# A change to a kernel

A Trainium2 kernel in raw Bass. Each change is traced through the code before it is run; then its result is given, and at the end why.

## The inputs

From the reference program:

~~~python
kernel_name = 'mk_dlrm_tower_d1_rec_r8_60fe41'
~~~

The reference program's inputs, by name, type and shape:

~~~text
dense_ctx: float32 [512, 16]
ids: int32 [512, 32]
tbl_0: float32 [12500, 64]
tbl_1: float32 [12500, 64]
tbl_2: float32 [12500, 64]
tbl_3: float32 [125000, 64]
tbl_4: float32 [1000, 64]
tbl_5: float32 [12500, 64]
tbl_6: float32 [1250, 64]
tbl_7: float32 [1000, 64]
tbl_8: float32 [1250, 64]
tbl_9: float32 [1250, 64]
tbl_10: float32 [12500, 64]
tbl_11: float32 [1000, 64]
tbl_12: float32 [1250, 64]
tbl_13: float32 [125000, 64]
tbl_14: float32 [125000, 64]
tbl_15: float32 [1000, 64]
tbl_16: float32 [1000, 64]
tbl_17: float32 [12500, 64]
tbl_18: float32 [12500, 64]
tbl_19: float32 [1000, 64]
tbl_20: float32 [12500, 64]
tbl_21: float32 [1000, 64]
tbl_22: float32 [1250, 64]
tbl_23: float32 [1000, 64]
tbl_24: float32 [1250, 64]
tbl_25: float32 [1250, 64]
tbl_26: float32 [1250, 64]
tbl_27: float32 [1000, 64]
tbl_28: float32 [1000, 64]
tbl_29: float32 [1250, 64]
tbl_30: float32 [1000, 64]
tbl_31: float32 [1000, 64]
W_top1: float32 [272, 512]
b_top1: float32 [512]
W_top2: float32 [512, 256]
b_top2: float32 [256]
W_top3: float32 [256, 1]
L0_rec_kernel: float32 [64, 496, 64]
L0_rec_W: float32 [256, 496]
L0_rec_b: float32 [256]
~~~

## The kernel

This version passes the check below.

~~~python
from contextlib import ExitStack
import concourse.bass as bass
from concourse import mybir
FIELDS, DIM = 32, 64
PAIRS = FIELDS * (FIELDS - 1) // 2
PAIR_SPLIT = 4
PBLOCK = PAIRS // PAIR_SPLIT
BATCH, ROWS = 512, 128
TILES = BATCH // ROWS
STEPS = TILES // 2
D1, CTX, H1, H2 = 256, 16, 512, 256
SPLIT_FROM = 20
PREPS = FIELDS // 2
WHOLE_PREPS = SPLIT_FROM // 2
SLOT_PREPS = (PREPS - WHOLE_PREPS) // 2
ACT_SHARE = 0.42
POOL_UNITS = (20, 23, 26, 29, 32, 35, 38, 41)
POOL_LEVELS = (32, 16, 8)
POOL_LAG = 5
KCHUNK = 32 * DIM
ROWS_LAG = 1
RAW_BUFFERS = 3
def first_column(j):
    return (j // 2) * (j // 2 - 1) * DIM if j % 2 == 0 else (j // 2) ** 2 * DIM
def first_split_column(j):
    return (j * (j - 1) - SPLIT_FROM * (SPLIT_FROM - 1)) // 2 * DIM
KCOLS = first_column(SPLIT_FROM + 1)
KCHUNKS = -(-KCOLS // KCHUNK)
SPLIT_COLS = first_split_column(FIELDS)
def cut_units():
    units = []
    for j in range(1, FIELDS):
        parts = 1 if j <= 16 else 2 if j < FIELDS - 2 else 3
        edges = [j * c // parts for c in range(parts + 1)]
        units += [(j, a, b - a) for a, b in zip(edges, edges[1:])]
    return units
UNITS_OF = cut_units()
UNITS = len(UNITS_OF)
SEED = 2 * UNITS
T_BUFFERS = 3
PRODUCT_BUFFERS = 6
assert UNITS % T_BUFFERS == 0 and UNITS % PRODUCT_BUFFERS == 0
TAIL_STAGES = 5
TAIL_AFTER = (14, 20, 26, 32, 38)
def act_pairs(u):
    return 0 if u in POOL_UNITS else max(1, round(UNITS_OF[u][2] * ACT_SHARE))
def sums_behind(u):
    own = [u - 1] if u > 1 and u - 1 not in POOL_UNITS else []
    pooled = [u - POOL_LAG] if u - POOL_LAG in POOL_UNITS else []
    return own + pooled + ([u] if u == UNITS - 1 else [])
DVE_ORDER = [v for u in range(UNITS) for v in sums_behind(u)]
ACT_ORDER = [u for u in range(UNITS) if u not in POOL_UNITS]
assert sorted(DVE_ORDER) == list(range(1, UNITS)) and POOL_LAG < PRODUCT_BUFFERS
def summed(order, u):
    if u < 0:
        return summed(order, u + UNITS) - len(order)
    while u >= 0 and u not in order:
        u -= 1
    return order.index(u) + 1 if u >= 0 else 0
def prep_begun_by(u):
    prep = UNITS_OF[u][0] // 2
    return prep if u == 0 or UNITS_OF[u - 1][0] // 2 != prep else None
def last_unit(prep):
    return max(u for u, (j, *_) in enumerate(UNITS_OF) if j // 2 <= prep)
def slot_free(prep):
    if prep in (0, 1):
        return last_unit(WHOLE_PREPS - 2 + prep) + 1 - UNITS
    if prep in (WHOLE_PREPS, WHOLE_PREPS + 1):
        return last_unit(PREPS - 2 + prep - WHOLE_PREPS) + 1 - UNITS
    return last_unit(prep - 2) + 1
SPLIT_BEFORE = {6 + 2 * (j - SPLIT_FROM): j for j in range(SPLIT_FROM, FIELDS)}
def build(nc, tables, ids, k_cols, k_twice, w_pairs, b_pairs, ctx_t, w1, b1, w2, b2, w3, y):
    f32, f32r, i32 = mybir.dt.float32, mybir.dt.float32r, mybir.dt.int32
    ALU, ACT, AX = mybir.AluOpType, mybir.ActivationFunctionType, mybir.AxisListType
    ctx = ExitStack()
    with ctx:
        def sb(name, shape, dt=f32):
            return ctx.enter_context(nc.sbuf_tensor(name, shape, dt))
        def sem(name):
            return ctx.enter_context(nc.semaphore(name))
        k_sb = sb("k_sb", [128, KCOLS])
        ids_sb = sb("ids_sb", [ROWS, TILES + 1, FIELDS], i32)
        rows_id = [sb(f"rows_id{h}", [ROWS, FIELDS], i32) for h in range(2)]
        emb = [sb(f"emb{h}", [ROWS, FIELDS * DIM]) for h in range(2)]
        emb_parts = [[sb(f"emb_parts{s}{p}", [128, 2, ROWS], f32r) for p in range(2)] for s in range(2)]
        k_raw = [sb(f"k_raw{r}", [128, (FIELDS - 1) * DIM]) for r in range(RAW_BUFFERS)]
        k_split = sb("k_split", [128, SPLIT_COLS], f32r)
        emb_t = [[sb(f"emb_t{s}{p}", [128, ROWS]) for p in range(2)] for s in range(2)]
        product = [sb(f"product{g}", [ROWS, 16, DIM]) for g in range(PRODUCT_BUFFERS)]
        pij = [sb(f"pij{h}", [ROWS, PAIRS]) for h in range(2)]
        pij_t = sb("pij_t", [PBLOCK, PAIR_SPLIT, ROWS])
        z_t = sb("z_t", [128, D1 // 128, ROWS])
        h1_t = sb("h1_t", [128, H1 // 128, ROWS])
        h2_t = sb("h2_t", [128, H2 // 128, ROWS])
        y_row = sb("y_row", [1, ROWS + BATCH])
        ident = sb("ident", [128, 128])
        w_pairs_sb = sb("w_pairs_sb", [PBLOCK, PAIR_SPLIT, D1])
        b_pairs_sb = sb("b_pairs_sb", [128, D1 // 128])
        ctx_sb = sb("ctx_sb", [CTX, ROWS + BATCH])
        w1z_sb = sb("w1z_sb", [128, D1 // 128, H1])
        w1c_sb = sb("w1c_sb", [CTX, H1])
        b1_sb = sb("b1_sb", [128, H1 // 128])
        w2_sb = sb("w2_sb", [128, H1 // 128, H2])
        b2_sb = sb("b2_sb", [128, H2 // 128])
        w3_sb = sb("w3_sb", [128, H2 // 128])
        t_ps = [ctx.enter_context(nc.psum_tensor(f"t_ps{p}", [ROWS, 16, DIM], f32))
                for p in range(T_BUFFERS)]
        emb_ps = ctx.enter_context(nc.psum_tensor("emb_ps", [128, 512], f32))
        tail_ps = ctx.enter_context(nc.psum_tensor("tail_ps", [128, 512], f32))
        ids_loaded = sem("ids_loaded")
        ids_copied = sem("ids_copied")
        gathered = [[sem(f"gathered{h}_{m}") for m in range(FIELDS // 2)] for h in range(2)]
        k_loaded = [sem(f"k_loaded{c}") for c in range(KCHUNKS)]
        raw_loaded = [sem(f"raw_loaded{r}") for r in range(RAW_BUFFERS)]
        k_hi_ready = sem("k_hi_ready")
        k_split_ready = sem("k_split_ready")
        emb_hi_ready = sem("emb_hi_ready")
        pool_added = sem("pool_added")
        weights_loaded = sem("weights_loaded")
        zeroed = sem("zeroed")
        ident_ready = sem("ident_ready")
        emb_in_psum = sem("emb_in_psum")
        emb_copied = sem("emb_copied")
        rows_doubled = [sem(f"rows_doubled{s}") for s in range(2)]
        t_ready = sem("t_ready")
        product_ready = sem("product_ready")
        act_summed = sem("act_summed")
        dve_summed = sem("dve_summed")
        tail_mm = sem("tail_mm")
        tail_out = sem("tail_out")
        y_stored = sem("y_stored")
        gathers_begun = sem("gathers_begun")
        WEIGHTS = [(w_pairs_sb[:, :, :], w_pairs), (b_pairs_sb[:, :], b_pairs),
                   (w1z_sb[:, :, :], w1[0:D1, :].rearrange("(c p) o -> p c o", p=128)),
                   (ctx_sb[:, :], ctx_t), (w1c_sb[:, :], w1[D1:D1 + CTX, :]), (b1_sb[:, :], b1),
                   (w2_sb[:, :, :], w2.rearrange("(c p) o -> p c o", p=128)),
                   (b2_sb[:, :], b2), (w3_sb[:, :], w3)]
        block = ctx.enter_context(nc.Block())
        @block.sync
        def _(sp):
            sp.dma_start(ids_sb[:, 0:TILES, :], ids.rearrange("(t b) f -> b t f", b=ROWS)).then_inc(ids_loaded, 16)
            for c in range(KCHUNKS):
                if c >= 1:
                    sp.wait_ge(gathered[0][c - 1], 32)
                cols = slice(c * KCHUNK, min((c + 1) * KCHUNK, KCOLS))
                sp.dma_start(k_sb[:, cols], k_cols[:, cols]).then_inc(k_loaded[c], 16)
            sp.wait_ge(gathered[0][FIELDS // 2 - 4], 32)
            for to, of in WEIGHTS:
                sp.dma_start(to, of).then_inc(weights_loaded, 16)
            with sp.Fori(0, STEPS) as step:
                for h in range(2):
                    for prep in range(WHOLE_PREPS, PREPS):
                        slot, before = prep % 2, (prep - WHOLE_PREPS) // 2
                        sp.wait_ge(emb_copied, SEED + (step * 2 + h) * PREPS + prep + 1)
                        for p in range(2):
                            own, other = slice(p * DIM, (p + 1) * DIM), slice((1 - p) * DIM, (2 - p) * DIM)
                            parts = emb_parts[slot][p]
                            sp.dma_start(parts[other, :, :].bitcast(f32), parts[own, :, :].bitcast(f32))\
                              .then_inc(rows_doubled[slot], 16)
            sp.wait_ge(tail_out, SEED + (TILES + 1) * TAIL_STAGES)
            sp.dma_start(y, y_row[:, ROWS:ROWS + BATCH]).then_inc(y_stored, 16)
            sp.wait_ge(y_stored, 16)
        @block.gpsimd
        def _(pool):
            pool.memset(ident[:, :], 0.0).then_inc(ident_ready, 1)
            pool.wait_ge(ident_ready, 1)
            pool.affine_select(out=ident[:, :], in_=ident[:, :], compare_op=ALU.not_equal, fill=1.0,
                               base=0, pattern=[[-1, 128]], channel_multiplier=1).then_inc(ident_ready, 1)
            pool.wait_ge(ids_loaded, 16)
            def begin_gathers(step, h):
                pool.wait_ge(product_ready, SEED + (step * 2 + h - 1) * UNITS)
                pool.tensor_copy(rows_id[h][:, :], ids_sb[:, bass.ds(step * 2 + h, 1), :]
                                 if not isinstance(step, int) else ids_sb[:, step * 2 + h, :])\
                    .then_inc(ids_copied, 1)
                pool.wait_ge(ids_copied, step * 2 + h + 1)
                pool.sem_inc(gathers_begun, 1)
            def gather(h, fields):
                for f in fields:
                    pool.indirect_dma_start(
                        emb[h][:, f * DIM:(f + 1) * DIM], None, tables[f],
                        bass.IndirectOffsetOnAxis(rows_id[h][:, f:f + 1], 0),
                    ).then_inc(gathered[h][f // 2], 16)
            def add_products(step, h, u):
                tile, n = step * 2 + h, UNITS_OF[u][2]
                pool.wait_ge(product_ready, SEED + tile * UNITS + u + 1)
                for c, left in enumerate(POOL_LEVELS):
                    begun = (tile * len(POOL_UNITS) + POOL_UNITS.index(u)) * len(POOL_LEVELS) + c
                    terms = product[u % PRODUCT_BUFFERS]
                    if c > 0:
                        pool.wait_ge(pool_added, begun)
                    pool.tensor_tensor(terms[:, 0:n, 0:left], terms[:, 0:n, 0:left],
                                       terms[:, 0:n, left:2 * left], ALU.add).then_inc(pool_added, 1)
            begin_gathers(0, 0)
            gather(0, range(FIELDS))
            share = FIELDS // len(POOL_UNITS)
            with pool.Fori(0, STEPS) as step:
                for h in range(2):
                    if h == 0:
                        begin_gathers(step, 1)
                        for c, u in enumerate(POOL_UNITS):
                            gather(1, range(c * share, (c + 1) * share))
                            add_products(step, h, u)
                    else:
                        with pool.If(step < STEPS - 1):
                            begin_gathers(step + 1, 0)
                        for c, u in enumerate(POOL_UNITS):
                            with pool.If(step < STEPS - 1):
                                gather(0, range(c * share, (c + 1) * share))
                            add_products(step, h, u)
        @block.tensor
        def _(pe):
            pe.wait_ge(ident_ready, 2)
            pe.wait_ge(zeroed, 5)
            def transpose_rows(step, h, prep):
                pe.wait_ge(emb_copied, SEED + (step * 2 + h) * PREPS + prep)
                pe.wait_ge(gathered[h][prep], (step + 1) * 32)
                rows = emb[h][:, 2 * prep * DIM:(2 * prep + 2) * DIM]
                pe.transpose(emb_ps[:, 0:ROWS], rows, ident[:, :]).then_inc(emb_in_psum, 1)
            def tail(tile, before, stage):
                pe.wait_ge(tail_out, SEED + tile * TAIL_STAGES + stage)
                if stage == 0:
                    pe.wait_ge(dve_summed, SEED + tile * len(DVE_ORDER))
                    pe.wait_ge(act_summed, SEED + tile * len(ACT_ORDER))
                    for c in range(PAIR_SPLIT):
                        done = pe.transpose(tail_ps[0:PBLOCK, c * ROWS:(c + 1) * ROWS],
                                            pij[before][:, c * PBLOCK:(c + 1) * PBLOCK], ident[:, :])
                if stage == 1:
                    pe.wait_ge(weights_loaded, 16 * len(WEIGHTS))
                    for o in range(D1 // 128):
                        for c in range(PAIR_SPLIT):
                            done = pe.matmul(tail_ps[:, o * ROWS:(o + 1) * ROWS],
                                             w_pairs_sb[:, c, o * 128:(o + 1) * 128], pij_t[:, c, :],
                                             start=c == 0, stop=c == PAIR_SPLIT - 1)
                if stage == 2:
                    for o in range(H1 // 128):
                        for c in range(D1 // 128):
                            pe.matmul(tail_ps[:, o * ROWS:(o + 1) * ROWS],
                                      w1z_sb[:, c, o * 128:(o + 1) * 128], z_t[:, c, :],
                                      start=c == 0, stop=False)
                        done = pe.matmul(tail_ps[:, o * ROWS:(o + 1) * ROWS],
                                         w1c_sb[:, o * 128:(o + 1) * 128],
                                         ctx_sb[:, bass.ds(tile * ROWS, ROWS)],
                                         start=False, stop=True)
                if stage == 3:
                    for o in range(H2 // 128):
                        for c in range(H1 // 128):
                            done = pe.matmul(tail_ps[:, o * ROWS:(o + 1) * ROWS],
                                             w2_sb[:, c, o * 128:(o + 1) * 128], h1_t[:, c, :],
                                             start=c == 0, stop=c == H1 // 128 - 1)
                if stage == 4:
                    for c in range(H2 // 128):
                        done = pe.matmul(tail_ps[0:1, 0:ROWS], w3_sb[:, c:c + 1], h2_t[:, c, :],
                                         start=c == 0, stop=c == H2 // 128 - 1)
                done.then_inc(tail_mm, 1)
            with pe.Fori(0, STEPS) as step:
                for h in range(2):
                    transpose_rows(step, h, 0)
                    for u, (j, i0, n) in enumerate(UNITS_OF):
                        prep = prep_begun_by(u)
                        if prep is not None:
                            if prep + 1 < PREPS:
                                transpose_rows(step, h, prep + 1)
                            if prep < WHOLE_PREPS:
                                pe.wait_ge(emb_copied, SEED + (step * 2 + h) * PREPS + prep + 1)
                            else:
                                doubled = (step * 2 + h) * SLOT_PREPS + (prep - WHOLE_PREPS) // 2 + 1
                                pe.wait_ge(rows_doubled[prep % 2], doubled * 32)
                        pe.wait_ge(product_ready, SEED + (step * 2 + h) * UNITS + u + 1 - T_BUFFERS)
                        banks = [(a, min(8, n - a)) for a in range(0, n, 8)]
                        if j < SPLIT_FROM:
                            at = first_column(j) + i0 * DIM
                            for c in range(at // KCHUNK, (at + n * DIM - 1) // KCHUNK + 1):
                                pe.wait_ge(k_loaded[c], 16)
                            for a, w in banks:
                                done = pe.matmul(t_ps[u % T_BUFFERS][:, a:a + w, :],
                                                 emb_t[j // 2 % 2][j % 2][:, :],
                                                 k_sb[:, at + a * DIM:at + (a + w) * DIM],
                                                 start=True, stop=True)
                        else:
                            at = first_split_column(j) + i0 * DIM
                            pe.wait_ge(k_split_ready, j - SPLIT_FROM + 1)
                            for part in range(2):
                                for a, w in banks:
                                    done = pe.matmul(t_ps[u % T_BUFFERS][:, a:a + w, :],
                                                     emb_parts[j // 2 % 2][j % 2][:, part, :],
                                                     k_split[:, at + a * DIM:at + (a + w) * DIM],
                                                     start=part == 0, stop=part == 1)
                        done.then_inc(t_ready, 1)
                        if u in TAIL_AFTER:
                            tail(step * 2 + h, 1 - h, TAIL_AFTER.index(u))
            for stage in range(TAIL_STAGES):
                tail(TILES, 1, stage)
        @block.vector
        def _(dve):
            for s in range(2):
                for p in range(2):
                    dve.memset(emb_t[s][p][(1 - p) * DIM:(2 - p) * DIM, :], 0.0).then_inc(zeroed, 1)
            dve.memset(pij[1][:, :], 0.0).then_inc(zeroed, 1)
            def sum_products(step, h, u):
                j, i0, n = UNITS_OF[u]
                tile, n = step * 2 + h, n - act_pairs(u)
                terms = product[u % PRODUCT_BUFFERS][:, 0:n, :]
                if u in POOL_UNITS:
                    done = (tile * len(POOL_UNITS) + POOL_UNITS.index(u) + 1) * len(POOL_LEVELS)
                    dve.wait_ge(pool_added, done)
                    terms = product[u % PRODUCT_BUFFERS][:, 0:n, 0:POOL_LEVELS[-1]]
                dve.wait_ge(product_ready, SEED + tile * UNITS + u + 1)
                q = j * (j - 1) // 2 + i0
                dve.tensor_reduce(pij[h][:, q:q + n], terms, AX.X, ALU.add).then_inc(dve_summed, 1)
            def split_kernel(j):
                c, at = j - SPLIT_FROM, first_split_column(j)
                dve.wait_ge(k_hi_ready, c + 1)
                low = k_split[DIM:2 * DIM, at:at + j * DIM]
                dve.tensor_tensor(low, k_raw[c % RAW_BUFFERS][DIM:2 * DIM, 0:j * DIM],
                                  low.bitcast(f32), ALU.subtract).then_inc(k_split_ready, 1)
            def split_rows(step, h, prep):
                dve.wait_ge(emb_hi_ready, (step * 2 + h) * (PREPS - WHOLE_PREPS) + prep - WHOLE_PREPS + 1)
                for p in range(2):
                    parts, own = emb_parts[prep % 2][p], slice(p * DIM, (p + 1) * DIM)
                    done = dve.tensor_tensor(parts[own, 1, :], emb_ps[own, 0:ROWS],
                                             parts[own, 0, :].bitcast(f32), ALU.subtract)
                done.then_inc(emb_copied, 1)
            with dve.Fori(0, STEPS) as step:
                for h in range(2):
                    dve.wait_ge(tail_mm, SEED + (step * 2 + h - 1) * TAIL_STAGES + 1)
                    for u, (j, i0, n) in enumerate(UNITS_OF):
                        if h == 0 and i0 == 0 and j - 1 in SPLIT_BEFORE:
                            with dve.If(step < 1):
                                split_kernel(SPLIT_BEFORE[j - 1])
                        tile, before = step * 2 + h, u - PRODUCT_BUFFERS
                        dve.wait_ge(t_ready, SEED + tile * UNITS + u + 1)
                        dve.wait_ge(act_summed, SEED + tile * len(ACT_ORDER) + summed(ACT_ORDER, before))
                        dve.wait_ge(dve_summed, SEED + tile * len(DVE_ORDER) + summed(DVE_ORDER, before))
                        dve.tensor_tensor(
                            product[u % PRODUCT_BUFFERS][:, 0:n, :], t_ps[u % T_BUFFERS][:, 0:n, :],
                            emb[h][:, i0 * DIM:(i0 + n) * DIM].rearrange("p (i e) -> p i e", e=DIM),
                            ALU.mult).then_inc(product_ready, 1)
                        prep = prep_begun_by(u - ROWS_LAG) if u >= ROWS_LAG else None
                        if prep is not None and WHOLE_PREPS <= prep + 1 < PREPS:
                            split_rows(step, h, prep + 1)
                        for v in sums_behind(u):
                            sum_products(step, h, v)
        @block.scalar
        def _(act):
            for s in (product_ready, act_summed, dve_summed, t_ready, emb_copied, tail_mm, tail_out):
                act.nop().then_inc(s, SEED)
            def copy_rows(step, h, prep):
                tile = step * 2 + h
                act.wait_ge(emb_in_psum, tile * PREPS + prep + 1)
                act.wait_ge(t_ready, SEED + tile * UNITS + slot_free(prep))
                for p in range(2):
                    own = slice(p * DIM, (p + 1) * DIM)
                    to = emb_t[prep % 2][p][own, :] if prep < WHOLE_PREPS else emb_parts[prep % 2][p][own, 0, :]
                    done = act.copy(to, emb_ps[own, 0:ROWS])
                done.then_inc(emb_copied if prep < WHOLE_PREPS else emb_hi_ready, 1)
            def load_raw(c):
                at, cols = first_split_column(SPLIT_FROM + c), (SPLIT_FROM + c) * DIM
                act.dma_start(k_raw[c % RAW_BUFFERS][:, 0:cols], k_twice[:, at:at + cols])\
                   .then_inc(raw_loaded[c % RAW_BUFFERS], 16)
            def split_kernel(j):
                c, at = j - SPLIT_FROM, first_split_column(j)
                act.wait_ge(raw_loaded[c % RAW_BUFFERS], 16 * (c // RAW_BUFFERS + 1))
                act.copy(k_split[:, at:at + j * DIM], k_raw[c % RAW_BUFFERS][:, 0:j * DIM]).then_inc(k_hi_ready, 1)
                if c >= 1 and j + RAW_BUFFERS - 1 < FIELDS:
                    act.wait_ge(k_split_ready, c)
                    load_raw(c + RAW_BUFFERS - 1)
            def sum_products(step, h, u):
                j, i0, n = UNITS_OF[u]
                act.wait_ge(product_ready, SEED + (step * 2 + h) * UNITS + u + 1)
                q = j * (j - 1) // 2 + i0
                for i in range(n - act_pairs(u), n):
                    terms = product[u % PRODUCT_BUFFERS][:, i, :]
                    done = act.activation(terms, terms, ACT.Copy, accum_out=pij[h][:, q + i:q + i + 1])
                done.then_inc(act_summed, 1)
            for c in range(RAW_BUFFERS):
                load_raw(c)
            def tail(tile, stage):
                act.wait_ge(tail_mm, SEED + tile * TAIL_STAGES + stage + 1)
                if stage == 0:
                    done = act.copy(pij_t[:, :, :].rearrange("q c b -> q (c b)"), tail_ps[0:PBLOCK, :])
                if stage == 1:
                    act.wait_ge(weights_loaded, 16 * len(WEIGHTS))
                    for o in range(D1 // 128):
                        done = act.activation(z_t[:, o, :], tail_ps[:, o * ROWS:(o + 1) * ROWS],
                                              ACT.Identity, bias=b_pairs_sb[:, o:o + 1])
                if stage == 2:
                    for o in range(H1 // 128):
                        done = act.activation(h1_t[:, o, :], tail_ps[:, o * ROWS:(o + 1) * ROWS],
                                              ACT.Relu, bias=b1_sb[:, o:o + 1])
                if stage == 3:
                    for o in range(H2 // 128):
                        done = act.activation(h2_t[:, o, :], tail_ps[:, o * ROWS:(o + 1) * ROWS],
                                              ACT.Relu, bias=b2_sb[:, o:o + 1])
                if stage == 4:
                    done = act.copy(y_row[:, bass.ds(tile * ROWS, ROWS)] if not isinstance(tile, int) else
                                    y_row[:, tile * ROWS:(tile + 1) * ROWS], tail_ps[0:1, 0:ROWS])
                done.then_inc(tail_out, 1)
            with act.Fori(0, STEPS) as step:
                for h in range(2):
                    copy_rows(step, h, 0)
                    for u, (j, i0, n) in enumerate(UNITS_OF):
                        prep = prep_begun_by(u)
                        if h == 0 and i0 == 0 and j in SPLIT_BEFORE:
                            with act.If(step < 1):
                                split_kernel(SPLIT_BEFORE[j])
                        if prep is not None and prep + 1 < PREPS:
                            copy_rows(step, h, prep + 1)
                        if u not in POOL_UNITS:
                            sum_products(step, h, u)
                        if u in TAIL_AFTER:
                            tail(step * 2 + h, TAIL_AFTER.index(u))
            for stage in range(TAIL_STAGES):
                tail(TILES, stage)
def kernel(dense_ctx, ids, W_top1, b_top1, W_top2, b_top2, W_top3, L0_rec_kernel, L0_rec_W, L0_rec_b,
           **tbl):
    import numpy as np
    import concourse.bacc as bacc
    from concourse.bass_utils import run_bass_kernel_spmd
    def columns(v):
        return np.ascontiguousarray(np.asarray(v).reshape(-1, 128).T)
    i, j = np.triu_indices(FIELDS, k=1)
    number = {(int(a), int(b)): p for p, (a, b) in enumerate(zip(i, j))}
    order = [number[a, b] for b in range(FIELDS) for a in range(b)]
    kern = np.asarray(L0_rec_kernel)[:, order, :].reshape(DIM, PAIRS * DIM)
    k_cols = np.zeros((128, KCOLS), kern.dtype)
    for f in range(1, SPLIT_FROM):
        at, q, half = first_column(f), f * (f - 1) // 2 * DIM, f % 2 * DIM
        k_cols[half:half + DIM, at:at + f * DIM] = kern[:, q:q + f * DIM]
    k_twice = np.concatenate([kern[:, SPLIT_FROM * (SPLIT_FROM - 1) // 2 * DIM:]] * 2)
    w_pairs = np.asarray(L0_rec_W)[:, order].T.reshape(PAIR_SPLIT, PBLOCK, D1).transpose(1, 0, 2)
    ctx_t = np.zeros((CTX, ROWS + BATCH), np.asarray(dense_ctx).dtype)
    ctx_t[:, ROWS:] = np.asarray(dense_ctx).T
    arrays = {f"tbl_{f}": np.asarray(tbl[f"tbl_{f}"]) for f in range(FIELDS)}
    arrays |= {
        "ids": np.asarray(ids), "k_cols": k_cols, "k_twice": k_twice, "w_pairs": np.ascontiguousarray(w_pairs),
        "b_pairs": columns(L0_rec_b), "ctx_t": ctx_t,
        "w1": np.asarray(W_top1), "b1": columns(b_top1), "w2": np.asarray(W_top2),
        "b2": columns(b_top2), "w3": columns(W_top3),
    }
    nc = bacc.Bacc("TRN2", target_bir_lowering=False, num_devices=1)
    given = {name: nc.dram_tensor(name, a.shape, mybir.dt.from_np(a.dtype), kind="ExternalInput").ap()
             for name, a in arrays.items()}
    y = nc.dram_tensor("y", (1, BATCH), mybir.dt.float32, kind="ExternalOutput").ap()
    tables = [given.pop(f"tbl_{f}") for f in range(FIELDS)]
    build(nc, tables, *given.values(), y)
    got = run_bass_kernel_spmd(nc, [arrays], core_ids=[0])
    return got.results[0]["y"].reshape(BATCH, 1)
~~~

## The check

Each version is built for the chip and then run in the instruction-level simulator with its race detector on. The run must end, and the outputs must be finite and agree with the reference within bounds. A version can fail by a data race, a semaphore race, a deadlock, NaN or inf, wrong values, a read of memory that it has not written, or a refusal by the build. The simulator fills memory that was never written with NaN and refuses most reads of bytes that still belong to an earlier tile.

## Change 1, to the kernel above

~~~diff
--- before.py
+++ after.py
@@ -9,12 +9,13 @@
 TILES = BATCH // ROWS
 STEPS = TILES // 2
 D1, CTX, H1, H2 = 256, 16, 512, 256
-SPLIT_FROM = 20
+SPLIT_FROM = 26
 PREPS = FIELDS // 2
 WHOLE_PREPS = SPLIT_FROM // 2
-SLOT_PREPS = (PREPS - WHOLE_PREPS) // 2
 ACT_SHARE = 0.42
-POOL_UNITS = (20, 23, 26, 29, 32, 35, 38, 41)
+POOL_UNITS = ()
+GATHERS = 4
+GATHER_AT = (0, 1, 2, 3, 4, 5, 6, 7)
 POOL_LEVELS = (32, 16, 8)
 POOL_LAG = 5
 KCHUNK = 32 * DIM
@@ -38,7 +39,7 @@
 UNITS = len(UNITS_OF)
 SEED = 2 * UNITS
 T_BUFFERS = 3
-PRODUCT_BUFFERS = 6
+PRODUCT_BUFFERS = 8
 assert UNITS % T_BUFFERS == 0 and UNITS % PRODUCT_BUFFERS == 0
 TAIL_STAGES = 5
 TAIL_AFTER = (14, 20, 26, 32, 38)
@@ -63,11 +64,13 @@
 def last_unit(prep):
     return max(u for u, (j, *_) in enumerate(UNITS_OF) if j // 2 <= prep)
 def slot_free(prep):
-    if prep in (0, 1):
-        return last_unit(WHOLE_PREPS - 2 + prep) + 1 - UNITS
-    if prep in (WHOLE_PREPS, WHOLE_PREPS + 1):
-        return last_unit(PREPS - 2 + prep - WHOLE_PREPS) + 1 - UNITS
-    return last_unit(prep - 2) + 1
+    whole = prep < WHOLE_PREPS
+    same = [p for p in (range(WHOLE_PREPS) if whole else range(WHOLE_PREPS, PREPS)) if p % 2 == prep % 2]
+    before = same.index(prep) - 1
+    return last_unit(same[before]) + 1 - (UNITS if before < 0 else 0)
+def doublings(tiles, prep):
+    same = [p for p in range(WHOLE_PREPS, PREPS) if p % 2 == prep % 2]
+    return tiles * len(same) + same.index(prep) + 1
 SPLIT_BEFORE = {6 + 2 * (j - SPLIT_FROM): j for j in range(SPLIT_FROM, FIELDS)}
 def build(nc, tables, ids, k_cols, k_twice, w_pairs, b_pairs, ctx_t, w1, b1, w2, b2, w3, y):
     f32, f32r, i32 = mybir.dt.float32, mybir.dt.float32r, mybir.dt.int32
@@ -150,7 +153,7 @@
             with sp.Fori(0, STEPS) as step:
                 for h in range(2):
                     for prep in range(WHOLE_PREPS, PREPS):
-                        slot, before = prep % 2, (prep - WHOLE_PREPS) // 2
+                        slot = prep % 2
                         sp.wait_ge(emb_copied, SEED + (step * 2 + h) * PREPS + prep + 1)
                         for p in range(2):
                             own, other = slice(p * DIM, (p + 1) * DIM), slice((1 - p) * DIM, (2 - p) * DIM)
@@ -192,20 +195,22 @@
                                        terms[:, 0:n, left:2 * left], ALU.add).then_inc(pool_added, 1)
             begin_gathers(0, 0)
             gather(0, range(FIELDS))
-            share = FIELDS // len(POOL_UNITS)
             with pool.Fori(0, STEPS) as step:
                 for h in range(2):
                     if h == 0:
                         begin_gathers(step, 1)
-                        for c, u in enumerate(POOL_UNITS):
-                            gather(1, range(c * share, (c + 1) * share))
-                            add_products(step, h, u)
                     else:
                         with pool.If(step < STEPS - 1):
                             begin_gathers(step + 1, 0)
-                        for c, u in enumerate(POOL_UNITS):
-                            with pool.If(step < STEPS - 1):
-                                gather(0, range(c * share, (c + 1) * share))
+                    for u in range(UNITS):
+                        if u in GATHER_AT:
+                            c = GATHER_AT.index(u) * GATHERS
+                            if h == 0:
+                                gather(1, range(c, c + GATHERS))
+                            else:
+                                with pool.If(step < STEPS - 1):
+                                    gather(0, range(c, c + GATHERS))
+                        if u in POOL_UNITS:
                             add_products(step, h, u)
         @block.tensor
         def _(pe):
@@ -263,8 +268,7 @@
                             if prep < WHOLE_PREPS:
                                 pe.wait_ge(emb_copied, SEED + (step * 2 + h) * PREPS + prep + 1)
                             else:
-                                doubled = (step * 2 + h) * SLOT_PREPS + (prep - WHOLE_PREPS) // 2 + 1
-                                pe.wait_ge(rows_doubled[prep % 2], doubled * 32)
+                                pe.wait_ge(rows_doubled[prep % 2], doublings(step * 2 + h, prep) * 32)
                         pe.wait_ge(product_ready, SEED + (step * 2 + h) * UNITS + u + 1 - T_BUFFERS)
                         banks = [(a, min(8, n - a)) for a in range(0, n, 8)]
                         if j < SPLIT_FROM:
~~~

### Trace

1. The diff, hunk by hunk.
 - Constants: `SPLIT_FROM` 20→26 resizes `k_sb` and `k_split`. `SLOT_PREPS` goes. `POOL_UNITS` is empty. `GATHERS` and `GATHER_AT` are new.
 - `PRODUCT_BUFFERS` 6→8: two more `product` buffers.
 - `slot_free` is rewritten and `doublings` is new: these set thresholds on `t_ready` and `rows_doubled`.
 - Sync: the unused `before` goes.
 - Pool: `share` goes; gathers are spread by `GATHER_AT`, and `add_products` never runs.
 - PE: the `rows_doubled` wait uses `doublings`.

2. Unit table. j=1..16 gives 16 units, j=17..29 gives 26, and j=30,31 give 6, so UNITS=48. 48%3=0 and 48%8=0, so the assert holds. Unit of j=24 is 30, j=26 is 34, j=28 is 38, j=30 is 42. WHOLE_PREPS=13, so the split preps are 13, 14, 15.

3. Space. `KCOLS` = first_column(27) = 169*64 = 10816 (was 6400), +17664 bytes per partition. `SPLIT_COLS` = (992-650)/2*64 = 10944 (was 19584), -34560 bytes. Two products add 8192. The net is -8704, so SBUF shrinks. PSUM is unchanged.

4. `k_sb` chunks. KCHUNKS = 6. Sync's waits are on `gathered[0][0..4]`. j=25 covers 9216..10816, ending in chunk 5, and PE waits on each chunk touched. The host loop `for f in range(1, SPLIT_FROM)` fills columns up to 10816, and `np.zeros` fills the rest. Could sync's `gathered[0][c-1], 32` be met by a second round of gathers? That round follows all tile-0 products, which need chunk 5, so sync has passed. The later wait on `gathered[0][12]` precedes the weights, which PE needs at u=20 of tile 0. No ambiguity remains.

5. Kernel split. `SPLIT_BEFORE` = {6:26, 8:27, 10:28, 12:29, 14:30, 16:31}. ACT splits at those j; DVE at j=7, 9, ..., 17, each with an i0==0 unit. Raw loads: c=0,1,2 first, then 3,4,5 from c=1,2,3 behind `act.wait_ge(k_split_ready, c)`, which frees buffer (c-1)%3. Is there a cycle? ACT at j=8 (c=1) needs the DVE split at the start of j=7; DVE needs only unit j=6, for which ACT has already copied its rows. PE first reads `k_split` at u=34, waiting for `j - SPLIT_FROM + 1`. It closes.

6. `slot_free` by hand.
 - prep 0: evens 0..12, before=-1 picks 12; last_unit(12)=33, so 34-48=-14. The previous user of slot 0 in `emb_t` is prep 12, as required.
 - prep 1: picks 11; last_unit 29, giving -18.
 - prep 2: last_unit(0)+1 = 1.
 - prep 13: list [13,15], picks 15: 48-48=0. All of the previous tile must be multiplied.
 - prep 14: list [14], picks itself: last_unit 41, giving -6.
 - prep 15: last_unit(13)+1 = 38.
 The odd number of split preps is exactly where the old formula would have named the wrong prep; the new one follows `prep % 2`, as do the `emb_t` and `emb_parts` indices.

7. `doublings`. Sync adds 32 per prep to `rows_doubled[prep % 2]`. Slot 1 receives preps 13 and 15, 64 per tile; slot 0 receives prep 14, 32 per tile. PE waits: tile 0 prep 13 → 32, prep 15 → 64, prep 14 → 32; tile 3 prep 15 → (3*2+2)*32 = 256, prep 14 → 128. These match the cumulative totals. Can increments for prep 15 fill the wait for 13? The Trainium skill's DMA page warns that two DMAs in flight on one semaphore can satisfy a wait early. Here ACT writes prep 15 only after `t_ready` reaches unit 37 done, and PE did those units after the prep 13 wait. Only the two DMAs of one prep are in flight, and the wait takes their full 32.

8. Split rows pipeline. ACT copies 13, 14, 15 at u=30, 34, 38; DVE subtracts after products 31, 35, 39, waiting `emb_hi_ready` tile*3+1, +2, +3. PE transposes them at u=30, 34, 38 behind `emb_copied` 13, 14, 15. PE at u=34 needs the prep 13 doubling, fed from DVE at u=31: t_ready of 31 is already issued. At u=42 the feed is DVE at u=39. Each prep's transpose waits for the previous prep's `emb_copied`, so the mixed ACT and DVE increments stay in one chain and `emb_ps` is not overwritten early. No cycle.

9. Summation with no pool units. `act_pairs` = max(1, round(0.42n)): unit 0 gives ACT its only pair, unit 1 one of two. `sums_behind(u)` yields u-1 for u>1, plus 47 at the end; `DVE_ORDER` is 1..47, so the sorted assert holds, and no DVE slice is empty. `ACT_ORDER` has 48 entries. `POOL_LAG` 5 < 8.

10. Product reuse. At u=0, before=-8: `summed(ACT_ORDER, -8)` = 41-48 = -7 and DVE 40-47 = -7, both meaning unit 40 of the previous tile, the last holder of buffer 0. At u=8, ACT needs 1 and DVE 0; unit 0 has no DVE sum. At u=47, unit 39 in both orders. ACT's in-place writes touch pairs disjoint from DVE's slice. The `pij` reuse stays behind DVE's `tail_mm` wait, and PE's stage 0 waits with lengths 47 and 48.

11. Removed Pool pacing. The waits that vanish are `add_products`' `product_ready` and `pool_added`. Did those protect `emb`? `begin_gathers(step, 1)` waits SEED + step*96, i.e. all products of tile 2*step-1, the previous reader of `emb[1]`; `begin_gathers(step+1, 0)` waits for tile 2*step. Those products follow every transpose and every `gathered` wait of that tile, so `rows_id` and `emb` are both free. `GATHER_AT` covers 8*4 = 32 fields, 0..31 once. The last step's If skips the extra round. `gathered` is again 32 per tile per pair.

12. Gather burst. At the start 64 gathers can be queued together, where previously 36 preceded the first pacing wait. The skill's hang page names too many descriptors for the Pool carveout as a cause. With 128 rows each, 64*128 = 8192 per side; at 16 B that is 128 KiB, against 16 partitions of 16 KiB = 256 KiB. It fits by that arithmetic, though how the builder divides the ring is not shown.

13. Leftover names. `SLOT_PREPS` had one use, replaced. `pool_added` is neither waited nor incremented on any emitted path, since `add_products` and its DVE branch are under `in POOL_UNITS`. fp32 now covers more j, so accuracy does not fall.

14. Weighing. No fault was reached. The riskiest new access is the rewrite of `emb_parts[1]` by preps 13 and 15, closed by `act.wait_ge(t_ready, SEED + tile * UNITS + slot_free(prep))`; the unpaced gathers are closed by the `product_ready` wait in `begin_gathers`. The forecast is a pass, with the gather burst as the residue of doubt.

Verdict before the run: it passes the check (chance of passing: 89 in 100).

### Result

The version passed the check.

## Why change 1 passed

A near version failed with a data race:

~~~text
RaceCondition: Single-core race (core 0)
READ(emb_parts10) without proper synchronization with prior op WRITE(emb_parts10) that updates rows_doubled1 to 80, but this READ only waited on rows_doubled1 >= 64. The prior op is SDMA packets on HWDGE queue of SP (qSPDynamicHW) engines 0,1,2,3,4,5,6,7,8,9,10,11,12,13,14,15 (#22 on engine 0).
Prior Instruction I-105 :  SP DMACopy wait:S[emb_copied]>=R[SP_tmp_102] out=[dt.float32@emb_parts10_set+16384:[[256, 64], [1, 256]]] in=[dt.float32@emb_parts10_set:[[256, 64], [1, 256]]] queue=qSPDynamicHW mode=Copy oob_is_err=True cce_op=AluOpType.bypass single_packet=False ant_dge_precooked=False  update:S[rows_doubled1]+=16
[cut]
~~~

From that version to this one:

~~~diff
--- before.py
+++ after.py
@@ -13,5 +13,4 @@
 PREPS = FIELDS // 2
 WHOLE_PREPS = SPLIT_FROM // 2
-SLOT_PREPS = (PREPS - WHOLE_PREPS) // 2
 ACT_SHARE = 0.42
 POOL_UNITS = ()
@@ -66,9 +65,11 @@
     return max(u for u, (j, *_) in enumerate(UNITS_OF) if j // 2 <= prep)
 def slot_free(prep):
-    if prep in (0, 1):
-        return last_unit(WHOLE_PREPS - 2 + prep) + 1 - UNITS
-    if prep in (WHOLE_PREPS, WHOLE_PREPS + 1):
-        return last_unit(PREPS - 2 + prep - WHOLE_PREPS) + 1 - UNITS
-    return last_unit(prep - 2) + 1
+    whole = prep < WHOLE_PREPS
+    same = [p for p in (range(WHOLE_PREPS) if whole else range(WHOLE_PREPS, PREPS)) if p % 2 == prep % 2]
+    before = same.index(prep) - 1
+    return last_unit(same[before]) + 1 - (UNITS if before < 0 else 0)
+def doublings(tiles, prep):
+    same = [p for p in range(WHOLE_PREPS, PREPS) if p % 2 == prep % 2]
+    return tiles * len(same) + same.index(prep) + 1
 SPLIT_BEFORE = {6 + 2 * (j - SPLIT_FROM): j for j in range(SPLIT_FROM, FIELDS)}
 def build(nc, tables, ids, k_cols, k_twice, w_pairs, b_pairs, ctx_t, w1, b1, w2, b2, w3, y):
@@ -153,5 +154,5 @@
                 for h in range(2):
                     for prep in range(WHOLE_PREPS, PREPS):
-                        slot, before = prep % 2, (prep - WHOLE_PREPS) // 2
+                        slot = prep % 2
                         sp.wait_ge(emb_copied, SEED + (step * 2 + h) * PREPS + prep + 1)
                         for p in range(2):
@@ -268,6 +269,5 @@
                                 pe.wait_ge(emb_copied, SEED + (step * 2 + h) * PREPS + prep + 1)
                             else:
-                                doubled = (step * 2 + h) * SLOT_PREPS + (prep - WHOLE_PREPS) // 2 + 1
-                                pe.wait_ge(rows_doubled[prep % 2], doubled * 32)
+                                pe.wait_ge(rows_doubled[prep % 2], doublings(step * 2 + h, prep) * 32)
                         pe.wait_ge(product_ready, SEED + (step * 2 + h) * UNITS + u + 1 - T_BUFFERS)
                         banks = [(a, min(8, n - a)) for a in range(0, n, 8)]
~~~

It holds at the PE wait before matmuls on split rows: `pe.wait_ge(rows_doubled[prep % 2], doublings(step * 2 + h, prep) * 32)`. With `SPLIT_FROM = 26` the split preps are 13, 14 and 15, so slot 1 gets two preps (64 increments) per tile and slot 0 one (32). `doublings` counts each slot by its own length: tile 1's prep 13 waits for 96.

The near version kept `SLOT_PREPS = (PREPS - WHOLE_PREPS) // 2`, which is 1 here. Its prep 13 waited for (1 + 0 + 1) * 32 = 64 in tile 1, a total that tile 0's preps 13 and 15 had already reached. The message fits: a read of `emb_parts10` "only waited on rows_doubled1 >= 64" while the SP copy raises it to 80. That is 64 + 16, likely tile 1's prep 13 with p = 0. In the kernel before, six split preps made three per slot, so the quotient was exact.

The rule comes from the message and from the Trainium skill's DMA page: only the full completion count shows that a DMA's data has landed.

The old `slot_free` also named wrong preps (14 before 13, 11 before 0). There the `emb_in_psum` wait still orders the rewrite behind the earlier matmuls, since PE completes them in program order; a failure from it alone was not run.

The trace in hindsight. The forecast was right. Step 7 decided it: slot 1 gains 64 per tile, slot 0 gains 32, and tile 3's waits of 256 and 128 recount correctly. Step 6 recounts too: -14, -18, 1, 0, -6, 38.

Step 14 misplaces the weak point: "riskiest new access is the rewrite of `emb_parts[1]`". The near run broke on the PE read after doubling, with a wait of 64 where 96 was due; the rewrite is ordered by `emb_in_psum` as well.

Step 12's 16 B per descriptor is documented; what it assumes is one descriptor per gathered row on each side, and that a ring may fill all of its 16 partitions. Its 64 gathers against 36, and 128 KiB, recount. The pass settles that doubt for the simulator only; a chip was not run. The numbers of steps 3, 5, 8, 9, 10 and 11 stand.

To carry over. When a split point moves so that items no longer divide evenly over alternating slots, recount each slot's semaphore total per tile and check the wait in the second tile, where a stale total first satisfies it.
